# A change to a kernel

A Trainium2 kernel in raw Bass. Each change is traced through the code before it is run; then its result is given, and at the end why.

## The inputs

From the reference program:

~~~python
kernel_name = 'mk_decoder_preln_d2_seqx_r8_6da7cf'
~~~

The reference program's inputs, by name, type and shape:

~~~text
x: float32 [16, 128, 128]
ctx_1024: float32 [16, 128, 128]
L0_attn_mask: bool [256, 256]
L0_attn_Wq: float32 [128, 128]
L0_attn_Wk: float32 [128, 128]
L0_attn_Wv: float32 [128, 128]
L0_attn_Wout: float32 [128, 128]
L0_xattn_w_out: float32 [128, 128]
L0_xattn_b_out: float32 [128]
L0_ffn_W_exp: float32 [128, 512]
L0_ffn_b_exp: float32 [512]
L0_ffn_up_weights: float32 [9, 256, 2, 2]
L0_ffn_up_bias: float32 [512]
L0_ffn_down_weights: float32 [9, 256, 2, 2]
L0_ffn_W_con: float32 [512, 128]
L0_ffn_b_con: float32 [128]
L0_ffn_down_bias: float32 [128]
L1_attn_W_Q: float32 [512, 128]
L1_attn_W_K: float32 [512, 128]
L1_attn_W_V: float32 [512, 128]
L1_attn_W_g_w: float32 [512, 128]
L1_attn_W_g_b: float32 [512]
L1_attn_W_O: float32 [128, 512]
L1_attn_decay_log: float32 [8]
L1_xattn_Wq: float32 [128, 128]
L1_xattn_bq: float32 [128]
L1_xattn_Wk: float32 [128, 128]
L1_xattn_bk: float32 [128]
L1_xattn_Wv: float32 [128, 128]
L1_xattn_bv: float32 [128]
L1_xattn_Wo: float32 [128, 128]
L1_xattn_bo: float32 [128]
L1_ffn_Wr: float32 [128, 8]
L1_ffn_br: float32 [8]
L1_ffn_W1: float32 [8, 128, 512]
L1_ffn_b1: float32 [8, 512]
L1_ffn_W2: float32 [8, 512, 128]
L1_ffn_b2: float32 [8, 128]
~~~

## The kernel

This version passes the check below. Parts that the changes do not touch are left out, as marked.

~~~python
import numpy as np
from contextlib import ExitStack
import concourse.bass as bass
from concourse import mybir
FP32 = mybir.dt.float32
BF16 = mybir.dt.bfloat16
I32 = mybir.dt.int32
U32 = mybir.dt.uint32
ALU = mybir.AluOpType
ACT = mybir.ActivationFunctionType
AX = mybir.AxisListType
B = 16
T = 128
D = 128
EPS = 1e-5
G, J = 4, 4
DH = D // (G * J)
EARLY, LATE = slice(0, 12), slice(12, B)
class Core:
    def __init__(self, nc, ctx):
        self.nc, self.ctx = nc, ctx
# ... lines 22 to 24 left out
        self.rstd = self.sb("rstd", [T, B, 1])
        self.dev = self.sb("dev", [T, B])
        self.var = self.sb("var", [T, B])
# ... lines 28 to 31 left out
        self.ones = self.sb("ones", [128, 128])
# ... lines 33 to 35 left out
        self.bank = [ctx.enter_context(nc.psum_tensor(f"bank{i}", [128, 512], FP32)) for i in range(8)]
        self.layer_sems = []
    def sb(self, name, shape, dt=FP32):
        return self.ctx.enter_context(self.nc.sbuf_tensor(name, shape, dt))
# ... lines 40 to 54 left out
def variance(core, dve, seqs, s_var, n=0):
    st, mean, dev, var = core.stats[:, seqs, :], core.mean[:, seqs, 0], core.dev[:, seqs], core.var[:, seqs]
# ... lines 57 to 65 left out
def inverse_deviation(core, pool, seqs, s_var, s_rstd, n=0):
# ... lines 67 to 74 left out
class AttnMem:
    def __init__(self, core, part):
        def sb(name, shape, dt=FP32):
            return part.enter_context(core.nc.sbuf_tensor(name, shape, dt))
# ... lines 79 to 94 left out
        self.wq, self.wk, self.wv = (sb(f"at_{w}", [D, D]) for w in ("wq", "wk", "wv"))
        self.ctx = sb("at_ctx", [T, B, D])
        self.bias = sb("at_bias", [T, D])
Q = 4
K_SLOTS = 3
GROUPS = B // Q
V = 2 * B
LO, HI = 5, 4
def spin(core, pe, bank, n):
    for _ in range(n):
        pe.matmul(bank[:, 0:128], core.ident_b[:, :], core.ident_b[:, :], start=True, stop=True)
# ... lines 106 to 133 left out
def attention(core, m, f, lin, a, sems, then):
# ... lines 135 to 139 left out
     col_made, biased, up_done, gelu_done, down_done, ff_done, ff_stat) = sems.at
# ... lines 141 to 145 left out
    scale = float(DH) ** -0.5
    SELF, CROSS = range(GROUPS), range(GROUPS, 2 * GROUPS)
# ... lines 148 to 185 left out
        for dst, src in ((lin.gap, "c_gap"), (lin.tri, "c_tri"), (lin.gate_bias, "gate_bias_col")):
# ... lines 187 to 202 left out
        for dst, src in ((lin.wq, "lin_WqT"), (lin.wk, "lin_WkT"), (lin.wv, "lin_WvT"), (lin.wg, "lin_WgT")):
# ... lines 204 to 225 left out
    def gpsimd(pool):
        def inverse(vg):
            seqs = slice(Q * (vg % GROUPS), Q * (vg % GROUPS) + Q)
            pool.wait_ge(varied, 6 * (vg + 1))
            pool.tensor_tensor(core.var[:, seqs], core.var[:, seqs], core.eps[:, seqs], ALU.add).then_inc(rstd, 1)
            pool.wait_ge(rstd, 3 * vg + 1)
            pool.tensor_tensor(core.rstd[:, seqs, 0], core.var[:, seqs], core.neg_half[:, seqs], ALU.pow)\
                .then_inc(rstd, 1)
            pool.wait_ge(rstd, 3 * vg + 2)
            pool.tensor_tensor(m.shift[:, seqs], m.neg_mean[:, seqs], core.rstd[:, seqs, 0], ALU.mult)\
                .then_inc(rstd, 1)
# ... lines 237 to 243 left out
        def residual(g):
            seqs = slice(Q * (g % GROUPS), Q * (g % GROUPS) + Q)
# ... lines 246 to 249 left out
        def values(g):
            seqs = slice(Q * (g - GROUPS), Q * (g - GROUPS) + Q)
# ... lines 252 to 255 left out
        def fold(step):
# ... lines 257 to 268 left out
            else:
                pool.wait_ge(folded, step)
                dst, one, two = fold_views(row, f.part, forward=not down)
                pool.tensor_tensor(dst, one, two, ALU.add).then_inc(folded, 1)
        def fold_bias(stage):
            row, w, n = (f.bias_lo, f.w_lo, stage) if stage < LO else (f.bias_hi, f.w_hi, stage - LO)
            part = f.part_lo if stage < LO else f.part_hi
# ... lines 276 to 282 left out
            dst, one, two = fold_views(row, part, forward=True)
# ... lines 284 to 340 left out
    def scalar(act):
        def normalise(s):
# ... lines 343 to 347 left out
            act.activation(m.n[:, g % 2, s % Q, :], core.x[:, b, :], ACT.Identity,
                           bias=m.shift[:, b:b + 1], scale=core.rstd[:, b, :]).then_inc(normed, 1)
        def copy_round(r):
# ... lines 351 to 363 left out
            else:
                if kind == "k" and g >= 2:
                    act.wait_ge(k_made, Q * (g - 1))
                dst = m.kT if kind == "k" else m.q
# ... lines 368 to 375 left out
        def copy_mix(i):
            cols = slice(0 if i - 1 < V else 2, 3 if i >= 2 else 2)
# ... lines 378 to 429 left out
    def vector(dve):
        def vary(vg):
            seqs = slice(Q * (vg % GROUPS), Q * (vg % GROUPS) + Q)
            st, dev, var = core.stats[:, seqs, :], core.dev[:, seqs], core.var[:, seqs]
# ... lines 434 to 493 left out
        ones = m.v[:, :, :, :, :].rearrange("p s b h w -> p (s b h w)")\
# ... lines 495 to 731 left out
class FoldMem:
    def __init__(self, core, part):
        sb = core.sb
        def sb_part(name, shape):
            return part.enter_context(core.nc.sbuf_tensor(name, shape, FP32))
# ... lines 737 to 743 left out
        self.part = sb_part("fo_part", [D, 2, H3])
# ... lines 745 to 761 left out
class LinMem:
    def __init__(self, core):
        sb = core.sb
        self.wq, self.wk, self.wv, self.wg = (sb(f"li_{w}", [D, C4 * 128]) for w in ("wq", "wk", "wv", "wg"))
        self.wo = sb("li_wo", [128, C4, D])
        self.gate_bias = sb("li_gate_bias", [128, C4])
        self.decay = sb("li_decay", [T, H4])
        self.gap = sb("li_gap", [T, T])
        self.tri = sb("li_tri", [T, T])
        self.mask = sb("li_mask", [T, H4, T])
        self.loaded = core.keep_sem("li_loaded")
# ... lines 773 to 786 stand in the diff
        self.iota = sb("au_iota", [128, T])
        self.ctx = sb("au_ctx", [T, 2, Q, D])
        self.loaded, self.zeroed, self.scaled = core.sems("ac", "loaded zeroed scaled")
        self.ctx_loaded = core.sems("ac", "ctx_loaded0 ctx_loaded1")
    def load_ctx(self, sp, a, g):
# ... lines 792 to 798 stand in the diff
        sp.dma_start(self.out_bias[:, :], a["L1_xattn_bo"].partition_broadcast(T)).then_inc(self.loaded, 16)
        self.load_ctx(sp, a, 0)
        self.load_ctx(sp, a, 1)
        sp.wait_ge(self.zeroed, 3)
        for dst, src in zip(self.bias, ("L1_xattn_bq", "L1_xattn_bk", "L1_xattn_bv")):
            for i in range(Q):
                sp.dma_start(dst[0:1, i, :], a[src].unsqueeze(0)).then_inc(self.loaded, 16)
    def make_constants(self, pool):
        for t in self.bias:
            pool.memset(t[:, :, :], 0.0).then_inc(self.zeroed, 1)
# ... lines 809 to 816 stand in the diff
     clipped, raised, tanhed, v_copied, zeroed, phi_done, a_done, decayed, num_done, den_done, inv_done,
     y_done, y_turned, gated, out_done, x_done) = core.sems(
        "li",
# ... lines 820 to 833 stand in the diff
    bank_a, bank_num = core.bank[4:6], (core.bank[1], core.bank[7])
    bank_y, bank_z = bank_num
    ro_var, ro_rstd = then.s_var, then.s_rstd
    half = H4 // 2
# ... lines 838 to 853 stand in the diff
    exp_k, exp_q = sb("li_exp_k", [128, C4, T]), sb("li_exp_q", [128, C4, T])
    phi_k = sb("li_phi_k", [128, C4, T])
    phi_q = sb("li_phi_q", [128, C4, T])
    v = sb("li_v", [T, H4, V1])
    tanh = sb("li_tanh", [128, C4, T])
    am = sb("li_am", [T, H4, T])
    den, inv = sb("li_den", [T, H4]), sb("li_inv", [T, H4])
# ... lines 861 to 873 stand in the diff
    lag = sb("au_lag", [128, HALVES, 8])
    w, w_tot, w_inv = sb("au_w", [128, HALVES, TOP]), sb("au_w_tot", [128, HALVES]), sb("au_w_inv", [128, HALVES])
# ... lines 876 to 893 stand in the diff
        normalise(core, dve, n[:, :], 0).then_inc(normed, 1)
    def vector(dve):
        def prepare(b):
            dve.wait_ge(turned, b)
            normalise(core, dve, n[:, :], b).then_inc(normed, 1)
# ... lines 899 to 912 left out
        def divide(b):
# ... lines 914 to 919 left out
            dve.reciprocal(inv[:, :], den[:, :]).then_inc(inv_done, 1)
# ... lines 921 to 932 left out
        def finish(b):
# ... lines 934 to 936 left out
            dve.bn_stats(core.stats[:, b, :], core.x[:, b, :]).then_inc(stat, 1)
        def step(b, first=False, left=2):
# ... lines 939 to 955 left out
        dve.wait_ge(s_rstd, 2 * groups)
        step(0, first=True)
        with dve.Fori(1, B - 2) as b:
            step(b)
        dve.wait_ge(stat, EARLY.stop)
        variance(core, dve, EARLY, au_early)
        step(B - 2, left=1)
        def au_prepare(g, par):
            for i in range(Q):
# ... lines 965 to 983 stand in the diff
        gate(B - 2)
        decay(B - 1)
        finish(B - 2)
        divide(B - 1)
        gate(B - 1)
        finish(B - 1)
        dve.wait_ge(stat, B)
        variance(core, dve, LATE, au_var)
        au_prepare(1, 1)
        dve.wait_ge(au_rstd, 2)
# ... lines 994 to 1000 stand in the diff
            dve.wait_ge(corr_copied, i + 1)
            dve.max(top_v[:, i, :], corr[:, i, :]).then_inc(top, 1)
        dve.wait_ge(top, HALVES)
        for i in range(HALVES):
            dve.max_index(top_i[:, i, :], top_v[:, i, :], corr[:, i, :]).then_inc(idx, 1)
        dve.tensor_tensor(w[:, :, :], top_v[:, :, 0:TOP], top_v[:, :, 0:1].to_broadcast([128, HALVES, TOP]),
                          ALU.subtract).then_inc(coded, 1)
        dve.wait_ge(idx, HALVES)
        dve.tensor_copy(lag[:, :, :], top_i[:, :, :]).then_inc(coded, 1)
        dve.wait_ge(w_exp, 1)
        dve.tensor_reduce(w_tot[:, :], w[:, :, :], AX.X, ALU.add).then_inc(w_sum, 1)
        dve.wait_ge(w_sum, 1)
        dve.reciprocal(w_inv[:, :], w_tot[:, :]).then_inc(w_sum, 1)
        dve.wait_ge(w_sum, 2)
        dve.tensor_tensor(w[:, :, :], w[:, :, :], w_inv[:, :].unsqueeze(2).to_broadcast([128, HALVES, TOP]),
                          ALU.mult).then_inc(w_sum, 1)
        dve.wait_ge(w_sum, 3)
        dve.wait_ge(coded, 2)
        for i in range(HALVES):
            for k in range(TOP):
                dve.tensor_scalar(pick[:, i, k, :], iota[:, :], lag[:, i, k:k + 1], w[:, i, k:k + 1],
                                  ALU.is_equal, ALU.mult).then_inc(kernels, 1)
        count = HALVES * TOP
        for step in (2, 1):
            dve.wait_ge(kernels, count)
# ... lines 1026 to 1037 stand in the diff
                              core.x[:, Q * g:Q * g + Q, :], ALU.add).then_inc(au_x_done, 1)
# ... lines 1039 to 1051 stand in the diff
            variance(core, dve, four_seqs(g), ro_var, g)
            if g >= 1:
                then.dve_prepare(dve, g - 1)
        then.dve_prepare(dve, groups - 1)
    def gpsimd(pool):
        au.make_constants(pool)
        inverse_deviation(core, pool, EARLY, au_early, au_early_rstd)
# ... lines 1059 to 1080 stand in the diff
    def act_turn(act, b, bank=bank_k):
        act.wait_ge(turned, b + 1)
        act.activation(nT[:, :], bank[:, 0:T], ACT.Copy).then_inc(n_copied, 1)
    def scalar(act):
        def turn(b):
            act_turn(act, b, bank_v)
        def features(b):
            for i, (proj, bank, clip, ex) in enumerate(((k_proj, bank_k, clip_k, exp_k),
                                                        (q_proj, bank_q, clip_q, exp_q))):
                act.wait_ge(proj, b + 1)
                act.activation(clip[:, :, :], by_chunk(bank[:, :]), ACT.Relu, scale=-1.0)\
                    .then_inc(clipped, 1)
                act.wait_ge(clipped, 2 * b + i + 1)
                act.activation(ex[:, :, :], clip[:, :, :], ACT.Exp, scale=-1.0).then_inc(raised, 1)
        def values(b, first=False):
# ... lines 1096 to 1098 left out
            act.activation(v[:, :, 0:K4], bank_v[:, :].rearrange("p (h w) -> p h w", h=H4), ACT.Copy)\
                .then_inc(v_copied, 1)
        def gates(b, first=False):
# ... lines 1102 to 1104 left out
            for c in range(C4):
                ins = act.activation(tanh[:, c, :], bank_g[:, c * T:(c + 1) * T], ACT.Tanh,
                                     bias=m.gate_bias[:, c:c + 1], scale=0.5)
            ins.then_inc(tanhed, 1)
        features(0)
        values(0, first=True)
        turn(1)
        gates(0, first=True)
        with act.Fori(1, B - 1) as b:
            features(b)
            values(b)
            turn(b + 1)
            gates(b)
# ... lines 1118 to 1140 stand in the diff
        act.wait_ge(k_turned, 1)
        act.activation(kern_t[:, :], core.bank[4][:, 0:BH], ACT.Copy).then_inc(k_copied, 1)
        for r in range(2):
# ... lines 1144 to 1159 stand in the diff
        mm.then_inc(proj, 1)
    def pe_turn(pe):
        pe.wait_ge(normed, 1)
        pe.transpose(bank_k[:, 0:T], n[:, :], core.ident[:, :]).then_inc(turned, 1)
    def pe_keys(pe):
        pe.wait_ge(m.loaded, 80)
        pe.wait_ge(n_copied, 1)
        pe_project(pe, m.wk, bank_k, k_proj)
    def pe_queries(pe):
        pe_project(pe, m.wq, bank_q, q_proj)
    def pe_values_and_gate(pe):
        pe.matmul(bank_v[:, :], nT[:, :], m.wv[:, :], start=True, stop=True).then_inc(v_proj, 1)
        pe_project(pe, m.wg, bank_g, gate_proj)
    def tensor(pe):
        def turn(b):
            pe.wait_ge(v_copied, b)
            pe.wait_ge(normed, b + 1)
            pe.transpose(bank_v[:, 0:T], n[:, :], core.ident[:, :]).then_inc(turned, 1)
# ... lines 1178 to 1181 left out
        def project_v(b):
            pe.matmul(bank_v[:, :], nT[:, :], m.wv[:, :], start=True, stop=True).then_inc(v_proj, 1)
# ... lines 1184 to 1194 left out
        def numerator(b, first=False):
            pe.wait_ge(v_copied, b + 1)
# ... lines 1197 to 1217 left out
        def step(b, first=False, left=2):
# ... lines 1219 to 1223 left out
            numerator(b, first)
# ... lines 1225 to 1229 left out
                turn(b + 2)
        turn(1)
        step(0, first=True)
        with pe.Fori(1, B - 2) as b:
            step(b)
# ... lines 1235 to 1295 stand in the diff
        pe.wait_ge(kernels, 5)
        spin(core, pe, core.bank[7], 14)
        pe.wait_ge(kernels, HALVES * TOP + 2)
        for i in range(HALVES):
            mm = pe.transpose(core.bank[4][:, i * 128:(i + 1) * 128], pick[:, i, 0, :], core.ident[:, :])
# ... lines 1301 to 1334 stand in the diff
    programs.pe_turn, programs.pe_keys, programs.pe_queries = pe_turn, pe_keys, pe_queries
    programs.pe_values_and_gate = pe_values_and_gate
    return programs
E6 = 8
H6 = 512
# ... lines 1340 to 1357 left out
class RouteMem:
    def __init__(self, core):
        sb = core.sb
        self.wr, self.br = sb("ro_wr", [D, E6]), sb("ro_br", [T, E6])
        self.iota = sb("ro_iota", [T, E6])
# ... lines 1363 to 1367 left out
        self.place = sb("ro_place", [128, 3])
# ... lines 1369 to 1372 left out
        self.loaded, = core.sems("rc", "loaded")
    def load(self, sp, a):
        for dst, src in ((self.wr, a["L1_ffn_Wr"]), (self.br, a["L1_ffn_br"].partition_broadcast(T)),
# ... lines 1376 to 1379 left out
            sp.dma_start(dst[:, :], src).then_inc(self.loaded, 16)
        sp.dma_start(self.trial_bits[:, :, :].rearrange("t i e -> t (i e)"),
                     a["c_trial_bits"].partition_broadcast(T)).then_inc(self.loaded, 16)
        sp.dma_start(self.b1[:, :, :], a["moe_b1_col"].rearrange("p (e c) -> p e c", e=E6)).then_inc(self.loaded, 16)
        sp.dma_start(self.b2[:, :, :].rearrange("p e d -> p (e d)"),
                     a["L1_ffn_b2"].rearrange("e d -> (e d)").partition_broadcast(T)).then_inc(self.loaded, 16)
def experts(core, m, a, out, ctx, sems):
    nc = core.nc
    groups = B // Q
# ... lines 1389 to 1391 left out
    wr, br, iota, trial_bits, same, earlier, lanes, lane, place, kinds, spare, b1, b2 = (
        m.wr, m.br, m.iota, m.trial_bits, m.same, m.earlier, m.lanes, m.lane, m.place, m.kinds, m.spare, m.b1, m.b2)
    (made, s_var, s_rstd, normed, turned, n_copied, step, levelled, summed, slotted, slots_turned, split,
     coded, stored) = core.sems(
# ... lines 1396 to 1403 left out
    bank_n, bank_l, bank_c, bank_v = core.bank[4:6], core.bank[6], core.bank[3], core.bank[7]
    bank_x, bank_up, bank_y, bank_m = core.bank[0], core.bank[1:3], core.bank[5:8], core.bank[3:5]
# ... lines 1406 to 1417 left out
    def sb(name, shape, dt=FP32):
        return ctx.enter_context(nc.sbuf_tensor(name, shape, dt))
    n, nT = sb("mo_n", [T, B, ROW]), sb("mo_nT", [D, 2, Q * T])
# ... lines 1421 to 1435 left out
    part = sb("mo_part", [128, 2, T])
# ... lines 1437 to 1458 left out
    def fetch(eng, g):
        seqs = slice(Q * g, Q * g + Q)
# ... lines 1461 to 1525 left out
    def scalar(act):
# ... lines 1527 to 1534 left out
        def copy_x(e):
            act.wait_ge(*x_turned(e + 1))
            first, count = (0, 3) if e % 2 == 0 else (3, 2)
            act.activation(xT[:, e // 2 % 2, first * 128:(first + count) * 128], bank_x[:, 0:count * 128],
                           ACT.Copy).then_inc(x_copied.sem, 1)
        def bias(e):
# ... lines 1541 to 1543 left out
            for r, (tile, at, _) in enumerate(places(e)):
                ins = act.activation(gb2[at, e % 2, r, :], b2[at, e, :], ACT.Copy,
                                     scale=rows[at, e // 2, tile, D + e:D + e + 1])
# ... lines 1547 to 1549 left out
        for e in range(E6):
            for c in range(CH6):
                act.wait_ge(*up_done(CH6 * e + c + 1))
                act.activation(h[:, c, 0:width(e)], bank_up[c % 2][:, 0:width(e)], ACT.Silu,
                               bias=b1[:, e, c:c + 1]).then_inc(silu_done.sem, 1)
# ... lines 1555 to 1564 left out
    def pe_turn(pe, g):
        pe.wait_ge(normed, Q * (g + 1))
        if g >= 2:
            pe.wait_ge(n_copied, g - 1)
        for i in range(Q):
            mm = pe.transpose(bank_n[g % 2][:, i * T:(i + 1) * T], n[:, Q * g + i, 0:D], core.ident[:, :])
        mm.then_inc(turned, 1)
    def tensor(pe):
# ... lines 1573 to 1611 left out
        def mapping(e):
            pair, odd = divmod(e, 2)
# ... lines 1614 to 1629 left out
        def turn_x(e):
            pe.wait_ge(x_in[e], 48 if e % 2 == 0 else 32)
            first, count = (0, 3) if e % 2 == 0 else (3, 2)
# ... lines 1633 to 1677 left out
    def vector(dve):
        steps = 0
        def done(ins):
# ... lines 1681 to 1685 left out
        for dst, src in ((lanes_b, lanes), (same_b, same), (earlier_b, earlier), (spare_b, spare)):
# ... lines 1687 to 1702 left out
        second = done(dve.tensor_tensor(tmp[:, :, :], tmp[:, :, :], per_token(red[:, :]), ALU.is_equal))
# ... lines 1704 to 1708 left out
        inverse = done(dve.reciprocal(tot[:, :], tot[:, :]))
# ... lines 1710 to 1712 left out
        scaled = done(dve.tensor_tensor(ex[:, :, :], ex[:, :, :], per_token(tot[:, :]), ALU.mult))
# ... lines 1714 to 1720 left out
        for i in range(ROUNDS):
# ... lines 1722 to 1733 left out
            last = done(dve.scalar_tensor_tensor(
# ... lines 1735 to 1755 left out
        dve.tensor_tensor(slots[:, :], part[:, 0, :], part[:, 1, :], ALU.add).then_inc(slotted, 1)
# ... lines 1757 to 1772 left out
        for k in range(3):
            dve.tensor_scalar(codes[:, k, 0, :, :], hi[:, :, :], float(k), lane[:, 0:1],
                              ALU.is_equal, ALU.mult).then_inc(coded, 1)
            dve.scalar_tensor_tensor(out=codes[:, k, 1, :, :].rearrange("t b e -> t (b e)"), in0=flat(hi),
                                     scalar=float(k), in1=kind[0][:, :], op0=ALU.is_equal, op1=ALU.mult)\
                .then_inc(coded, 1)
        dve.wait_ge(*cast(4))
        def mark(e):
            if e >= 2:
                dve.wait_ge(*mapped(e - 1))
            for k in range(2):
                seqs = slice(B // 2 * k, B // 2 * k + B // 2)
# ... lines 1785 to 1787 left out
        def index(e):
            pair, odd = divmod(e, 2)
# ... lines 1790 to 1801 left out
        def gate(e):
            dve.wait_ge(*down_done(e + 1))
            dve.wait_ge(*biased(e + 1))
# ... lines 1805 to 1819 left out
        for g in range(groups):
            seqs = slice(Q * g, Q * g + Q)
# ... lines 1822 to 1829 left out
    programs.dve_prepare, programs.pe_turn, programs.pool_first = dve_prepare, pe_turn, pool_first
    return programs
def decoder(nc, a, out):
    with ExitStack() as ctx:
        core = Core(nc, ctx)
        lin = LinMem(core)
        with ExitStack() as part:
            f = FoldMem(core, part)
            m = AttnMem(core, part)
# ... lines 1839 to 1845 stand in the diff
        first = attention(core, m, f, lin, a, sems, second)
        with nc.Block() as block:
            @block.sync
            def _(sp):
                first.sync(sp)
                second.sync(sp)
                third.sync(sp)
            @block.gpsimd
            def _(pool):
                first.gpsimd(pool)
                second.gpsimd(pool)
# ... lines 1857 to 1863 left out
            def _(dve):
                first.vector(dve)
                second.vector(dve)
                third.vector(dve)
            @block.tensor
            def _(pe):
                first.tensor(pe)
                second.tensor(pe)
                third.tensor(pe)
def _constants():
    p = np.arange(128)
    c = {"c_ident": np.eye(128, dtype=np.float32)}
    c["c_mask_j"] = (p[:, None] // DH % J == np.arange(J)).astype(np.float32)
# ... lines 1877 to 1885 stand in the diff
    odd = row % 2
    c["c_place"] = np.stack([64 * odd, np.where(odd, 64 + REST, CAP), np.where(odd, 64 - REST, 4 * B * T)], axis=1)\
        .astype(np.float32)
    unused = p % 64 >= REST
    number = np.cumsum(unused) - 1 + SPARE * np.arange(PAIRS)[:, None]
    c["c_spare"] = np.stack([np.broadcast_to(T * unused, number.shape), number * unused], axis=1)        .reshape(2 * PAIRS, 128).T.astype(np.float32)
    fill, seq = 2 + np.arange(B * E6) % E6, np.arange(B * E6) // E6
    c["c_kinds"] = np.concatenate([seq + B * fill, -B * fill, B * (1 - fill)]).astype(np.float32)
    same = row[:, None] == row[None, :]
    c["c_same"] = same.astype(np.float32)
# ... lines 1896 to 1914 left out
def _butterfly_bias(w, high):
    n, parts = (1 << HI, 1 << LO) if high else (1 << LO, 1 << HI)
    pair, part = np.arange(n // 2), np.arange(parts)
# ... lines 1918 to 1926 left out
    return np.ascontiguousarray(np.concatenate(out, axis=1))
# ... lines 1928 to 1960 left out
~~~

## The check

Each version is built for the chip and then run in the instruction-level simulator with its race detector on. The run must end, and the outputs must be finite and agree with the reference within bounds. A version can fail by a data race, a semaphore race, a deadlock, NaN or inf, wrong values, a read of memory that it has not written, or a refusal by the build. The simulator fills memory that was never written with NaN and refuses most reads of bytes that still belong to an earlier tile.

## Change 1, to the kernel above

~~~diff
--- before.py
+++ after.py
@@ -773,14 +773,13 @@
 NH5 = 16
 D5 = D // NH5
 TOP = 4
-COS, SIN, CAS, SAC = range(4)
+REAL, CORR, CROSS, EVEN, ODD, BACK, TURNED = range(7)
 BH = B * NH5
 HALVES = BH // 128
 class AutoMem:
     def __init__(self, core):
         sb = core.sb
-        self.dft = sb("au_dft", [T, 4, T])
-        self.inv = sb("au_inv", [T, T])
+        self.dft = sb("au_dft", [T, 7, T])
         self.wq, self.wk, self.wv, self.wo = (sb(f"au_{w}", [D, D]) for w in ("wq", "wk", "wv", "wo"))
         self.bias = [sb(f"au_bias_{w}", [T, Q, D]) for w in ("q", "k", "v")]
         self.out_bias = sb("au_out_bias", [T, D])
@@ -792,7 +791,7 @@
         sp.dma_start(self.ctx[:, g % 2, :, :], a["ctx_1024"][Q * g:Q * g + Q].rearrange("b t d -> t b d"))\
             .then_inc(self.ctx_loaded[g % 2], 16)
     def load(self, sp, a):
-        sp.dma_start(self.dft[:, :, :], a["c_dft"].rearrange("p (k t) -> p k t", k=4)).then_inc(self.loaded, 16)
+        sp.dma_start(self.dft[:, :, :], a["c_dft"].rearrange("p (k t) -> p k t", k=7)).then_inc(self.loaded, 16)
         for dst, src in ((self.wq, "auto_WqT"), (self.wk, "auto_WkT"), (self.wv, "auto_WvT"), (self.wo, "auto_WoT"),
                          (self.iota, "c_iota")):
             sp.dma_start(dst[:, :], a[src]).then_inc(self.loaded, 16)
@@ -809,8 +808,7 @@
         pool.wait_ge(self.loaded, 16 * (7 + 3 * Q))
         for t in self.bias:
             pool.tensor_scalar(t[0:1, :, :], t[0:1, :, :], float(T), None, ALU.mult).then_inc(self.scaled, 1)
-        pool.tensor_scalar(self.inv[:, :], self.dft[:, CAS, :], 1.0 / T, None, ALU.mult).then_inc(self.scaled, 1)
-        pool.wait_ge(self.scaled, 4)
+        pool.wait_ge(self.scaled, 3)
 def linear_and_correlation(core, m, au, ro, a, ctx, then):
     nc = core.nc
     (s_var, s_rstd, stat, au_early, au_early_rstd, normed, turned, n_copied, k_proj, q_proj, gate_proj, v_proj,
@@ -820,14 +818,14 @@
         "var rstd stat au_var au_rstd normed turned n_copied k_proj q_proj gate_proj v_proj clipped "
         "raised tanhed v_copied zeroed phi_done a_done decayed num_done den_done inv_done y_done y_turned "
         "gated out_done x_done")
-    (au_var, au_rstd, au_stat, au_normed, q_turned, c_turned, zq_copied, zc_copied, projected,
-     spectra, odd_done, even_done, diff_done, summed, corr_done, corr_copied, top, idx, coded, w_sum, w_exp,
-     kernels, k_turned, k_copied, k_spec, k_spec_copied, biased, y_cos_done, y_sin_done, conv_done, o_done,
+    (au_var, au_rstd, au_stat, au_normed, transformed, z_copied, projected, k_biased, q_biased, crossed,
+     paired, v_copied5, v_biased, summed, corr_done, corr_copied, top, idx, coded, w_sum, w_exp,
+     kernels, k_turned, k_copied, k_spec, k_spec_copied, biased, y_even_done, y_odd_done, o_done,
      o_copied, wo_done, au_x_done) = core.sems(
         "au",
-        "var rstd stat normed q_turned c_turned zq_copied zc_copied projected spectra "
-        "odd_done even_done diff_done summed corr_done corr_copied top idx coded w_sum w_exp kernels "
-        "k_turned k_copied k_spec k_spec_copied biased y_cos_done y_sin_done conv_done o_done o_copied "
+        "var rstd stat normed transformed z_copied projected k_biased q_biased crossed "
+        "paired v_copied v_biased summed corr_done corr_copied top idx coded w_sum w_exp kernels "
+        "k_turned k_copied k_spec k_spec_copied biased y_even_done y_odd_done o_done o_copied "
         "wo_done x_done")
     groups = B // Q
     bank_q, bank_k, bank_g, bank_v = core.bank[0], core.bank[6], core.bank[2], core.bank[3]
@@ -838,16 +836,16 @@
     V1 = K4 + 1
     def by_chunk(ap):
         return ap.rearrange("p (c t) -> p c t", c=C4)
-    dft, inv_dft, wq, wk, wv, wo, iota, cx = au.dft, au.inv, au.wq, au.wk, au.wv, au.wo, au.iota, au.ctx
+    dft, wq, wk, wv, wo, iota, cx = au.dft, au.wq, au.wk, au.wv, au.wo, au.iota, au.ctx
     bias, out_bias, ctx_loaded = au.bias, au.out_bias, au.ctx_loaded
-    bank_zq, bank_zc = core.bank[0], core.bank[6]
-    bank_qc, bank_qs, bank_ke, bank_ko = core.bank[2:6]
-    bank_vc, bank_vs = core.bank[1], core.bank[7]
+    bank_zz, bank_c = (core.bank[0], core.bank[6]), (core.bank[0], core.bank[6])
+    bank_kk, bank_qq = (core.bank[3], core.bank[7]), (core.bank[2], core.bank[1])
+    bank_x, bank_vv = core.bank[4], core.bank[5]
     def four(ap):
         return ap.rearrange("p (i d) -> p i d", i=Q)
     def sb(name, shape, dt=FP32):
         return ctx.enter_context(nc.sbuf_tensor(name, shape, dt))
-    y_cos, oT = sb("au_y", [T, B, D]), sb("au_oT", [D, 2, T])
+    y_even, oT = sb("au_y", [T, B, D]), sb("au_oT", [D, 2, 2 * T])
     n = sb("li_n", [T, D])
     nT = sb("li_nT", [D, T])
     clip_k, clip_q = sb("li_clip_k", [128, C4, T]), sb("li_clip_q", [128, C4, T])
@@ -861,13 +859,11 @@
     y = sb("li_y", [T, H4, K4])
     yT = sb("li_yT", [128, C4, T])
     n_au = sb("au_n", [T, 2, Q, D])
-    zq = sb("au_zq", [D, 2, 2, T])
-    zc = sb("au_zc", [D, 2, 2, T])
-    q_cas, q_sac = sb("au_q_cas", [T, Q, D]), sb("au_q_sac", [T, Q, D])
-    k_even = sb("au_k_even", [T, Q, D])
-    even, odd = sb("au_even", [T, 2, Q, D]), sb("au_odd", [T, 2, Q, D])
-    v_cos, v_sin = sb("au_v_cos", [T, B, D]), sb("au_v_sin", [T, B, D])
-    spec = sb("au_spec", [T, B, NH5])
+    z = sb("au_z", [D, 2, 2 * T])
+    q_sp, k_sp5 = sb("au_q_sp", [T, 2, Q, D]), sb("au_k_sp5", [T, 2, Q, D])
+    prod = sb("au_prod", [T, 2, 2, Q, D])
+    v_sp = sb("au_v_sp", [T, B, D])
+    spec = sb("au_spec", [T, 2, B, NH5])
     corr = sb("au_corr", [128, HALVES, T])
     top_v = sb("au_top_v", [128, HALVES, 8])
     top_i = sb("au_top_i", [128, HALVES, 8], U32)
@@ -876,18 +872,18 @@
     pick = sb("au_pick", [128, HALVES, TOP, T])
     kern_t = sb("au_kern_t", [T, BH])
     k_sp = sb("au_k_sp", [T, 2, B, NH5])
-    y_sin = sb("au_y_sin", [T, B, D])
-    def by_head(eng, y_cos, v, r, g, done):
+    y_odd = sb("au_y_odd", [T, B, D])
+    def by_head(eng, dst, r, g, done):
         seqs = slice(Q * g, Q * g + Q)
         k = k_sp[:, r, seqs, :].rearrange("p b h -> p (b h)").unsqueeze(2).to_broadcast([T, Q * NH5, D5])
-        eng.tensor_tensor(y_cos[:, seqs, :].rearrange("p i (h d) -> p (i h) d", d=D5),
-                          v[:, seqs, :].rearrange("p i (h d) -> p (i h) d", d=D5), k, ALU.mult)\
+        eng.tensor_tensor(dst[:, seqs, :].rearrange("p i (h d) -> p (i h) d", d=D5),
+                          v_sp[:, seqs, :].rearrange("p i (h d) -> p (i h) d", d=D5), k, ALU.mult)\
             .then_inc(done, 1)
     def sync(sp):
         au.load(sp, a)
         ro.load(sp, a)
         for g in range(2, groups):
-            sp.wait_ge(c_turned, Q * (g - 1))
+            sp.wait_ge(transformed, Q * (g - 1))
             au.load_ctx(sp, a, g)
     def dve_first(dve):
         dve.wait_ge(s_rstd, 2)
@@ -965,19 +961,20 @@
                 normalise(core, dve, n_au[:, par, i, :], Q * g + i).then_inc(au_normed, 1)
         def correlate(g, par):
             dve.wait_ge(projected, Q * (g + 1))
-            for dst, bank, b in ((q_cas[:, :, :], bank_qc, bias[0]), (k_even[:, :, :], bank_ke, bias[1]),
-                                 (q_sac[:, :, :], bank_qs, bias[0])):
-                dve.tensor_tensor(dst, four(bank[:, :]), b[:, :, :], ALU.add).then_inc(spectra, 1)
-            dve.wait_ge(spectra, 5 * g + 3)
-            dve.tensor_tensor(odd[:, par, :, :], four(bank_ko[:, :]), q_sac[:, :, :], ALU.mult)\
-                .then_inc(odd_done, 1)
-            dve.tensor_tensor(v_cos[:, Q * g:Q * g + Q, :], four(bank_vc[:, :]), bias[2][:, :, :], ALU.add)\
-                .then_inc(spectra, 1)
-            dve.tensor_copy(v_sin[:, Q * g:Q * g + Q, :], four(bank_vs[:, :])).then_inc(spectra, 1)
+            if g >= 2:
+                dve.wait_ge(paired, g - 1)
+            dve.tensor_tensor(k_sp5[:, par, :, :], four(bank_kk[par][:, :]), bias[1][:, :, :], ALU.add)\
+                .then_inc(k_biased, 1)
+            dve.wait_ge(k_biased, g + 1)
+            dve.tensor_tensor(prod[:, par, 1, :, :], four(bank_x[:, :]), k_sp5[:, par, :, :], ALU.mult)\
+                .then_inc(crossed, 1)
+            dve.tensor_tensor(q_sp[:, par, :, :], four(bank_qq[par][:, :]), bias[0][:, :, :], ALU.add)\
+                .then_inc(q_biased, 1)
         def head_sums(g, par):
-            dve.wait_ge(diff_done, g + 1)
-            dve.tensor_reduce(spec[:, bass.ds(Q * g, Q), :],
-                              even[:, par, :, :].rearrange("p i (h d) -> p i h d", d=D5), AX.X, ALU.add)\
+            dve.wait_ge(crossed, g + 1)
+            dve.wait_ge(paired, g + 1)
+            dve.tensor_reduce(spec[:, :, Q * g:Q * g + Q, :].rearrange("p k i h -> p k (i h)"),
+                              prod[:, par, :, :, :].rearrange("p k i (h d) -> p k (i h) d", d=D5), AX.X, ALU.add)\
                 .then_inc(summed, 1)
         dve.wait_ge(au_early_rstd, 2)
         au_prepare(0, 0)
@@ -994,7 +991,7 @@
         for g in range(groups):
             correlate(g, g % 2)
             if g + 2 < groups:
-                dve.wait_ge(q_turned, Q * (g + 1))
+                dve.wait_ge(transformed, Q * (g + 1))
                 au_prepare(g + 2, g % 2)
             head_sums(g, g % 2)
         for i in range(HALVES):
@@ -1026,12 +1023,6 @@
             dve.tensor_tensor(pick[:, :, 0:step, :], pick[:, :, 0:step, :], pick[:, :, step:2 * step, :],
                               ALU.add).then_inc(kernels, 1)
             count += 1
-        def convolve(g):
-            seqs = slice(Q * g, Q * g + Q)
-            dve.wait_ge(y_cos_done, g + 1)
-            dve.wait_ge(y_sin_done, g + 1)
-            dve.tensor_tensor(y_cos[:, seqs, :], y_cos[:, seqs, :], y_sin[:, seqs, :], ALU.add)\
-                .then_inc(conv_done, 1)
         def au_finish(g):
             dve.wait_ge(wo_done, Q * (g + 1))
             dve.tensor_tensor(core.x[:, Q * g:Q * g + Q, :], four(core.bank[2 + g % 2][:, :]),
@@ -1039,13 +1030,11 @@
             dve.wait_ge(au_x_done, g + 1)
             for b in range(Q * g, Q * g + Q):
                 dve.bn_stats(core.stats[:, b, :], core.x[:, b, :]).then_inc(au_stat, 1)
-        dve.wait_ge(k_spec_copied, 2)
+        dve.wait_ge(k_spec_copied, 1)
+        dve.wait_ge(v_biased, groups)
+        for g in range(groups):
+            by_head(dve, y_even, 0, g, y_even_done)
         dve.wait_ge(biased, B)
-        by_head(dve, y_cos, v_cos, 0, 0, y_cos_done)
-        for g in range(1, groups):
-            by_head(dve, y_cos, v_cos, 0, g, y_cos_done)
-            convolve(g - 1)
-        convolve(groups - 1)
         for g in range(groups):
             au_finish(g)
             dve.wait_ge(au_stat, Q * (g + 1))
@@ -1059,22 +1048,23 @@
         inverse_deviation(core, pool, LATE, au_var, au_rstd)
         for g in range(groups):
             par = g % 2
-            pool.wait_ge(spectra, 5 * g + 2)
+            pool.wait_ge(q_biased, g + 1)
             if g >= 2:
                 pool.wait_ge(summed, g - 1)
-            pool.tensor_tensor(even[:, par, :, :], q_cas[:, :, :], k_even[:, :, :], ALU.mult)\
-                .then_inc(even_done, 1)
-            pool.wait_ge(odd_done, g + 1)
-            pool.wait_ge(even_done, g + 1)
-            pool.tensor_tensor(even[:, par, :, :], even[:, par, :, :], odd[:, par, :, :], ALU.subtract)\
-                .then_inc(diff_done, 1)
+            pool.tensor_tensor(prod[:, par, 0, :, :], q_sp[:, par, :, :], k_sp5[:, par, :, :], ALU.mult)\
+                .then_inc(paired, 1)
+            pool.wait_ge(v_copied5, g + 1)
+            pool.tensor_tensor(v_sp[0:1, Q * g:Q * g + Q, :], v_sp[0:1, Q * g:Q * g + Q, :], bias[2][0:1, :, :],
+                               ALU.add).then_inc(v_biased, 1)
         pool.wait_ge(au_normed, B)
         with pool.Fori(0, B) as b:
             pool.tensor_tensor(core.x[:, b, :], core.x[:, b, :], out_bias[:, :], ALU.add).then_inc(biased, 1)
         pool.wait_ge(k_spec_copied, 2)
+        pool.wait_ge(v_biased, groups)
         for g in range(groups):
-            by_head(pool, y_sin, v_sin, 1, g, y_sin_done)
-        pool.wait_ge(conv_done, groups)
+            by_head(pool, y_odd, 1, g, y_odd_done)
+        pool.wait_ge(y_odd_done, groups)
+        pool.wait_ge(y_even_done, groups)
         then.pool_first(pool)
         for g in range(groups):
             inverse_deviation(core, pool, four_seqs(g), ro_var, ro_rstd, g)
@@ -1118,23 +1108,22 @@
         features(B - 1)
         values(B - 1)
         gates(B - 1)
-        def copy_transforms(b, par, reused=True):
-            act.wait_ge(q_turned, b + 1)
-            if reused:
+        def copy_transforms(b):
+            act.wait_ge(transformed, b + 1)
+            if b >= 2:
                 act.wait_ge(projected, b - 1)
-            act.activation(zq[:, par, :, :], bank_zq[:, 0:2 * T].rearrange("p (k t) -> p k t", k=2),
-                           ACT.Copy).then_inc(zq_copied, 1)
-            act.wait_ge(c_turned, b + 1)
-            act.activation(zc[:, par, :, :], bank_zc[:, 0:2 * T].rearrange("p (k t) -> p k t", k=2),
-                           ACT.Copy).then_inc(zc_copied, 1)
-        for par in range(2):
-            copy_transforms(par, par, reused=False)
-        with act.Fori(1, B // 2) as i:
-            for par in range(2):
-                copy_transforms(2 * i + par, par)
+            act.activation(z[:, b % 2, :], bank_zz[b % 2][:, 0:2 * T], ACT.Copy).then_inc(z_copied, 1)
+        def copy_values(g):
+            act.wait_ge(projected, Q * (g + 1))
+            act.activation(v_sp[:, Q * g:Q * g + Q, :], four(bank_vv[:, :]), ACT.Copy).then_inc(v_copied5, 1)
+        for b in range(B):
+            copy_transforms(b)
+            if b and b % Q == 0:
+                copy_values(b // Q - 1)
+        copy_values(groups - 1)
         for i in range(HALVES):
             act.wait_ge(corr_done, i + 1)
-            act.activation(corr[:, i, :], core.bank[i][:, 0:T], ACT.Copy, scale=1.0 / D5)\
+            act.activation(corr[:, i, :], bank_c[i][:, 0:T], ACT.Copy, scale=1.0 / D5)\
                 .then_inc(corr_copied, 1)
         act.wait_ge(coded, 1)
         act.activation(w[:, :, :], w[:, :, :], ACT.Exp).then_inc(w_exp, 1)
@@ -1144,16 +1133,13 @@
             act.wait_ge(k_spec, r + 1)
             act.activation(k_sp[:, r, :, :], core.bank[5 + r][:, 0:BH].rearrange("p (b h) -> p b h", b=B),
                            ACT.Copy).then_inc(k_spec_copied, 1)
-        def copy_o(b, par, reused=True):
-            act.wait_ge(o_done, b + 1)
-            if reused:
-                act.wait_ge(wo_done, b - 1)
-            act.activation(oT[:, par, :], core.bank[par][:, 0:T], ACT.Copy).then_inc(o_copied, 1)
-        for par in range(2):
-            copy_o(par, par, reused=False)
-        with act.Fori(1, B // 2) as i:
-            for par in range(2):
-                copy_o(2 * i + par, par)
+        def copy_o(i):
+            act.wait_ge(o_done, i + 1)
+            if i >= 2:
+                act.wait_ge(wo_done, 2 * (i - 1))
+            act.activation(oT[:, i % 2, :], core.bank[i % 2][:, 0:2 * T], ACT.Copy).then_inc(o_copied, 1)
+        for i in range(B // 2):
+            copy_o(i)
     def pe_project(pe, w, bank, proj):
         for c in range(C4):
             mm = pe.matmul(bank[:, c * T:(c + 1) * T], w[:, c * 128:(c + 1) * 128], nT[:, :], start=True, stop=True)
@@ -1235,61 +1221,78 @@
         step(B - 2, left=1)
         def transform(b):
             g, i = b // Q, b % Q
-            if b >= 1:
-                pe.wait_ge(zq_copied, b)
+            if b >= 2:
+                pe.wait_ge(z_copied, b - 1)
+            pe.wait_ge(ctx_loaded[g % 2], 16 * (g // 2 + 1))
+            pe.matmul(bank_zz[b % 2][:, T:2 * T], cx[:, g % 2, i, :], dft[:, REAL, :], start=True, stop=True)
             pe.wait_ge(au_normed, b + 1)
-            pe.matmul(bank_zq[:, 0:2 * T], n_au[:, g % 2, i, :],
-                      dft[:, CAS:SAC + 1, :].rearrange("p k t -> p (k t)"), start=True, stop=True)\
-                .then_inc(q_turned, 1)
-            if b >= 1:
-                pe.wait_ge(zc_copied, b)
-            pe.wait_ge(ctx_loaded[g % 2], 16 * (g // 2 + 1))
-            pe.matmul(bank_zc[:, 0:2 * T], cx[:, g % 2, i, :],
-                      dft[:, COS:SIN + 1, :].rearrange("p k t -> p (k t)"),
-                      start=True, stop=True).then_inc(c_turned, 1)
-        def project(b, first, last):
+            pe.matmul(bank_zz[b % 2][:, 0:T], n_au[:, g % 2, i, :], dft[:, REAL, :], start=True, stop=True)\
+                .then_inc(transformed, 1)
+        def project_kq5(b):
             g, i = b // Q, b % Q
             cols = slice(i * D, (i + 1) * D)
-            if first == 0:
-                pe.wait_ge(zq_copied, b + 1)
-                pe.wait_ge(zc_copied, b + 1)
-            for bank, z, wgt, reader, place in (
-                    (bank_qc, zq[:, b % 2, 0, :], wq, spectra, 5 * g - 4),
-                    (bank_ke, zc[:, b % 2, COS, :], wk, spectra, 5 * g - 3),
-                    (bank_qs, zq[:, b % 2, 1, :], wq, spectra, 5 * g - 2),
-                    (bank_ko, zc[:, b % 2, SIN, :], wk, odd_done, g),
-                    (bank_vc, zc[:, b % 2, COS, :], wv, spectra, 5 * g - 1),
-                    (bank_vs, zc[:, b % 2, SIN, :], wv, spectra, 5 * g))[first:last]:
-                if i == 0 and g >= 1:
-                    pe.wait_ge(reader, place)
-                mm = pe.matmul(bank[:, cols], z, wgt[:, :], start=True, stop=True)
-            if last == 6:
-                mm.then_inc(projected, 1)
+            pe.wait_ge(z_copied, b + 1)
+            if i == 0 and g >= 2:
+                pe.wait_ge(k_biased, g - 1)
+                pe.wait_ge(q_biased, g - 1)
+            pe.matmul(bank_kk[g % 2][:, cols], z[:, b % 2, T:2 * T], wk[:, :], start=True, stop=True)
+            pe.matmul(bank_qq[g % 2][:, cols], z[:, b % 2, 0:T], wq[:, :], start=True, stop=True)
+        def project_vx5(b):
+            g, i = b // Q, b % Q
+            cols = slice(i * D, (i + 1) * D)
+            if i == 0 and g >= 1:
+                pe.wait_ge(v_copied5, g)
+            pe.matmul(bank_vv[:, cols], z[:, b % 2, T:2 * T], wv[:, :], start=True, stop=True)
+            if i == 0 and g >= 1:
+                pe.wait_ge(crossed, g)
+            for r in range(2):
+                mm = pe.matmul(bank_x[64 * r:64 * r + 64, cols], z[:, b % 2, 64 - 64 * r:128 - 64 * r], wq[:, :],
+                               start=True, stop=True)
+            mm.then_inc(projected, 1)
         attend(B - 1)
         transform(0)
         out(B - 2)
         numerator(B - 1)
-        project(0, 0, 4)
+        project_kq5(0)
+        project_vx5(0)
         turn_y(B - 1)
         transform(1)
         out(B - 1)
-        project(1, 0, 4)
+        project_kq5(1)
+        project_vx5(1)
+        transform(2)
+        for b in range(2, Q):
+            transform(b + 1)
+            project_kq5(b)
+            project_vx5(b)
         pe.wait_ge(gated, B)
         pe.wait_ge(x_done, B)
-        project(0, 4, 6)
-        transform(2)
-        project(1, 4, 6)
-        for b in range(2, B):
-            if b + 1 < B:
-                transform(b + 1)
-            project(b, 0, 6)
+        for g in range(1, groups):
+            b = Q * g
+            project_kq5(b)
+            transform(b + 1)
+            project_kq5(b + 1)
+            project_vx5(b)
+            transform(b + 2)
+            project_vx5(b + 1)
+            project_kq5(b + 2)
+            transform(b + 3)
+            project_vx5(b + 2)
+            if b + Q < B:
+                transform(b + Q)
+            project_kq5(b + 3)
+            project_vx5(b + 3)
+        pe.wait_ge(z_copied, B)
         for i in range(HALVES):
             seqs = B // HALVES
             pe.wait_ge(summed, groups // HALVES * (i + 1))
-            pe.wait_ge(spectra, 5 * groups)
-            pe.matmul(core.bank[i][:, 0:T],
-                      spec[:, seqs * i:seqs * (i + 1), :].rearrange("p b h -> p (b h)"), inv_dft[:, :],
-                      start=True, stop=True).then_inc(corr_done, 1)
+            for k in range(2):
+                mm = pe.matmul(bank_c[i][:, 0:T],
+                               spec[:, k, seqs * i:seqs * (i + 1), :].rearrange("p b h -> p (b h)"),
+                               dft[:, CORR + k, :], start=(k == 0), stop=(k == 1))
+            mm.then_inc(corr_done, 1)
+            if i == 0:
+                pe.wait_ge(k_biased, groups)
             spin(core, pe, core.bank[7], 12)
         pe.wait_ge(kernels, 1)
         spin(core, pe, core.bank[7], 16)
@@ -1301,34 +1304,37 @@
         mm.then_inc(k_turned, 1)
         spin(core, pe, core.bank[7], 6)
         pe.wait_ge(k_copied, 1)
-        for r, k in enumerate((CAS, SAC)):
-            pe.matmul(core.bank[5 + r][:, 0:BH], dft[:, k, :], kern_t[:, :], start=True, stop=True)\
+        for r in range(2):
+            pe.matmul(core.bank[5 + r][:, 0:BH], dft[:, EVEN + r, :], kern_t[:, :], start=True, stop=True)\
                 .then_inc(k_spec, 1)
-        def inverse(b):
-            g, i = b // Q, b % Q
-            if i == 0:
-                pe.wait_ge(conv_done, g + 1)
-            if b >= 2:
-                pe.wait_ge(o_copied, b - 1)
-            pe.matmul(core.bank[b % 2][:, 0:T], y_cos[:, b, :], inv_dft[:, :], start=True, stop=True)\
-                .then_inc(o_done, 1)
-        def wo_out(b):
-            g, i = b // Q, b % Q
-            pe.wait_ge(o_copied, b + 1)
-            if i == 0 and g >= 2:
-                pe.wait_ge(au_x_done, g - 1)
-            pe.matmul(core.bank[2 + g % 2][:, i * D:(i + 1) * D], oT[:, b % 2, :], wo[:, :],
-                      start=True, stop=True).then_inc(wo_done, 1)
+        def inverse(p):
+            if p % 2 == 0:
+                pe.wait_ge(y_even_done, p // 2 + 1)
+                pe.wait_ge(y_odd_done, p // 2 + 1)
+            if p >= 2:
+                pe.wait_ge(o_copied, p - 1)
+            for i in range(2):
+                for k, y5 in enumerate((y_even, y_odd)):
+                    mm = pe.matmul(core.bank[p % 2][:, i * T:(i + 1) * T], y5[:, 2 * p + i, :], dft[:, BACK + k, :],
+                                   start=(k == 0), stop=(k == 1))
+            mm.then_inc(o_done, 1)
+        def wo_out(p):
+            pe.wait_ge(o_copied, p + 1)
+            for b in (2 * p, 2 * p + 1):
+                g, i = b // Q, b % Q
+                if i == 0 and g >= 2:
+                    pe.wait_ge(au_x_done, g - 1)
+                pe.matmul(core.bank[2 + g % 2][:, i * D:(i + 1) * D], oT[:, p % 2, (b % 2) * T:(b % 2 + 1) * T],
+                          wo[:, :], start=True, stop=True).then_inc(wo_done, 1)
         spin(core, pe, core.bank[7], 16)
-        pe.wait_ge(y_cos_done, 2)
-        spin(core, pe, core.bank[7], 8)
+        pe.wait_ge(y_even_done, 1)
+        spin(core, pe, core.bank[7], 4)
         inverse(0)
-        for b in range(B):
-            if b + 1 < B:
-                inverse(b + 1)
-            wo_out(b)
-            if b == B - 3:
-                then.pe_turn(pe, 0)
+        for p in range(B // 2):
+            if p + 1 < B // 2:
+                inverse(p + 1)
+            wo_out(p)
+        then.pe_turn(pe, 0)
     programs = Programs(sync, gpsimd, scalar, vector, tensor)
     programs.s_var, programs.s_rstd = s_var, s_rstd
     programs.dve_first, programs.act_turn = dve_first, act_turn
@@ -1839,7 +1845,7 @@
         au, ro = AutoMem(core), RouteMem(core)
         sems = AttnSems(core)
         with ExitStack() as part:
-            part.enter_context(nc.sbuf_tensor("last_y", [T, B * D + 2 * T], FP32))
+            part.enter_context(nc.sbuf_tensor("last_y", [T, B * D + 4 * T], FP32))
             third = experts(core, ro, a, out, part, sems)
         with ExitStack() as part:
             second = linear_and_correlation(core, lin, au, ro, a, part, third)
@@ -1877,9 +1883,18 @@
     gap = p[None, :] - p[:, None]
     c["c_gap"] = np.maximum(gap, 0).astype(np.float32)
     c["c_tri"] = (gap >= 0).astype(np.float32)
-    angle = 2 * np.pi * (p[:, None] * p[None, :] % T) / T
+    freq, second = p % 64 + 64 * (p == 64), p >= 64
+    angle = 2 * np.pi * (freq[:, None] * p[None, :] % T) / T
     cos, sin = np.cos(angle), np.sin(angle)
-    c["c_dft"] = np.concatenate([cos, sin, cos + sin, cos - sin], axis=1).astype(np.float32)
+    sin[[0, 64]] = 0
+    weight = np.where((p == 0) | (p == 64), 1.0, 2.0)[:, None] / T
+    imaginary = ((p > 64)[:, None] * np.ones(T)).astype(bool)
+    back = weight * np.where(imaginary, sin, cos)
+    turned = weight * np.where(second[:, None], -cos, sin)
+    turned[64] = 0
+    c["c_dft"] = np.concatenate([np.where(imaginary, sin, cos).T, weight * cos,
+                                 weight * np.where(second[:, None], -sin, sin), cos.T, sin.T, back, turned],
+                                axis=1).astype(np.float32)
     c["c_iota"] = np.tile(p.astype(np.float32), (128, 1))
     c["c_expert"] = (np.arange(E6) - E6).astype(np.float32)
     row = p % E6
~~~

### Trace

1. Hunks, in order.
- `dft` becomes `[T,7,T]` and `au_inv` goes: 5T floats become 7T. The load uses `k=7`.
- `make_constants`: the `inv` product goes, and `scaled` waits for 3.
- Semaphores are renamed. Banks: zz and c are (0,6), kk (3,7), qq (2,1), x 4, vv 5.
- SBUF: `oT` is doubled. `z`, `q_sp`, `k_sp5`, `prod`, `v_sp` and a two-part `spec` replace the old set. `y_odd` stands where `y_sin` stood, last in the part.
- `by_head`, `sync`, `correlate` and `head_sums` are rewritten, and `convolve` goes.
- Pool: one product per group, a row-0 bias for v, `y_odd`, and waits on `y_odd_done` and `y_even_done`.
- Act: `copy_transforms`, `copy_values`, paired `copy_o`.
- PE: `transform`, `project_kq5`, `project_vx5`, a two-term correlation, and a two-term `inverse`.
- `last_y` grows to `B * D + 4 * T`. The host builds seven matrices.

2. Is the packed spectrum correct? Rows 0..64 hold cosines and rows 65..127 sines of `p-64`. `prod[0]` gives QrKr below and QiKi above, weighted by cos. `bank_x` partitions 0..63 hold columns 64..127 of z (Qi) and partitions 64..127 hold columns 0..63 (Qr). `prod[1]` is then QiKr with +sin and QrKi with -sin. The old `(Qr+Qi)Kr-(Qr-Qi)Ki` times cas gives the same terms. Rows 0 and 64 of sin are zero, so the bias missing from `bank_x` is multiplied by zero.

3. Is the roll sign kept? Old: VrKc cos + ViKc sin - ViKs cos + VrKs sin. New `back` gives the first two, and `turned` gives sin on Vr and -cos on Vi. They are equal. The weights 1/T and 2/T replace the two halves. `EVEN + r` is 3, 4; `CORR + k` is 1, 2; `BACK + k` is 5, 6. The row-0 biases scaled by T are right, since row 0 sums ones.

4. Operands. `bank_x[64*r:64*r+64]` starts a column tile at 0 or 64 and lhsT has 64 columns, which is legal. The DVE product takes one PSUM and one SBUF input. Pool touches SBUF only. The reduce reads `p k (i h) d`, four dimensions, and writes `p k (i h)`.

5. z and zz run by hand. transform(2) waits `z_copied` 1, which frees bank 0. Act copy 2 waits `projected` 1, given by vx5(0). In the `range(2, Q)` loop, b=3 runs transform(4), which needs `au_normed` 5. DVE gives that in `au_prepare(1, 1)`, after `finish(B - 1)`, whose PE work `out(B-1)` is already issued. There is no cycle. At g=1, kq5(5) waits `z_copied` 6: copy 5 needs `projected` 4, met. transform(8) waits `ctx_loaded[0]` 32; SP waits `transformed` 4, met. At g=3, kq5(15) waits 16: copy 15 needs `projected` 14, given by vx5(13).

6. The other banks. g=1 writes banks 7 and 1 after `gated` B and `x_done` B. g=2 rewrites banks 3 and 2 after `k_biased` and `q_biased` 1. Bank 4 waits `crossed` g and bank 5 `v_copied5` g. The correlation waits `z_copied` B for banks 0 and 6, and the spin on bank 7 waits `k_biased` 4. Each guard names the reader of its bank.

7. Products. `k_sp5[par]` is rewritten after `paired` g-1, and Pool rewrites `prod[par, 0]` after `summed` g-1. `head_sums` waits `crossed` and `paired` g+1. Pool's g=2 wait `v_copied5` 3 needs transform(12), hence `au_prepare(3, 1)`, which comes after `correlate(1)`. It completes.

8. The moved read in `transform`. The old order was `wait_ge(au_normed, b + 1)` and then any matmul. `au_normed` follows `au_early_rstd`, which Pool increments after `pool.wait_ge(self.loaded, 16 * (7 + 3 * Q))`, so it covered `dft`. Now transform(0) waits only `ctx_loaded[0]` 16, and then the first matmul reads `dft[:, REAL, :]`. Who orders the `dft` load before it? That load increments `au.loaded`; `ctx_loaded` counts a different DMA, issued later. The Trainium skill's DMA page says that two DMAs through one queue are not ordered at completion and that only the full count proves landing. By that, a later DMA's semaphore likely proves nothing here.

9. Does an earlier PE wait carry it? `pe.wait_ge(m.loaded, 80)` is the linear block's. `attend(B - 1)` needs features that DVE makes in its steps, before DVE's `wait_ge(au_early_rstd, 2)`. `decay(B - 1)` stands after that wait, but PE needs it only in `numerator(B - 1)`, after transform(0). The bodies of `attend` and `step` are left out, but no printed line there waits on `au.loaded`. By the printed lines the read looks unordered with the DMA write, although in time the load is probably long over.

10. Lifetime of `y_odd`. Formerly `inverse` read only `y_cos`, held clear by `last_y`, and `y_sin` was dead at `conv_done`. Now PE reads `y_odd[:, 2 * p + i, :]` through p=7, after Pool has passed `y_odd_done` and `y_even_done` and run `then.pool_first`. `y_odd` is the last tensor of the part, at roughly 77 to 85 KB from its base, while `last_y` covers only `y_even` (8 KB) and `oT` (2 KB). `experts` starts from the same base with `n`, `nT`, `xT`, `rows`, `h` and more. Its full size and the waits of its loads are left out, so an overlap is possible but not proved. `y_even` and `oT` fill exactly 2048+512 floats, so those are safe.

11. Remaining places. `copy_o` waits `wo_done` 2(i-1), the two outputs of pair i-2. `inverse(p)` waits `o_copied` p-1. `wo_out` at g=2 waits `au_x_done` 1. SBUF of this part shrinks from 35 KB to 28 KB in the replaced set. AutoMem grows by 1 KB, and its neighbours cannot be summed.

12. Weighing. Arithmetic, banks and counts hold. Two accesses have lost their order: the `dft` read before `au_normed`, met first and present on every schedule, and the late read of `y_odd` outside the reserved span. Both are data races. What speaks for a pass is a detector that orders one queue's DMAs and an experts part that stays below `y_odd`. The forecast is a data race, first at the first matmul of transform(0).

Verdict before the run: it fails with a data race (chance of passing: 38 in 100).

### Result

The version passed the check. It also gave the right result on a Trainium2 chip.

## Why change 1 passed

A near version failed with a data race:

~~~text
RaceCondition: Single-core race (core 0)
WRITE(mo_n) without proper synchronization with prior op READ(au_oT) which is PE instruction #2795, but this WRITE is only synchronized with PE instructions through #2784.
Prior Instruction I-6129 :  PE Matmult wait:S[au_o_copied]>=6 out=[dt.float32@bank2_set+256:[[512, 128], [1, 128]]] in=[dt.float32@au_wo_set:[[128, 128], [1, 128]], dt.float32@au_oT_set+256:[[512, 128], [1, 128]]] start_tensor_calc=True stop_tensor_calc=True tile_size=(128, 128) tile_position=(0, 0)  update:S[au_wo_done]++1
[cut]
~~~

From that version to this one:

~~~diff
--- before.py
+++ after.py
@@ -1846,5 +1846,5 @@
         sems = AttnSems(core)
         with ExitStack() as part:
-            part.enter_context(nc.sbuf_tensor("last_y", [T, B * D + 2 * T], FP32))
+            part.enter_context(nc.sbuf_tensor("last_y", [T, B * D + 4 * T], FP32))
             third = experts(core, ro, a, out, part, sems)
         with ExitStack() as part:
~~~

The riskiest place is the doubled `oT = sb(..., [D, 2, 2 * T])`. `y_even` takes 2048 floats per partition and `oT` 512, so 2560 must stay clear of the experts part, whose space starts at the same base. `"last_y", [T, B * D + 4 * T]` reserves 2048 + 512 = 2560.

The near version reserved 2304. `mo_n`, likely the next tensor, then began on `oT[:, 1, :]`. Its message names that half: `au_oT_set+256`, read by a matmul into `bank2_set+256` that waits `au_o_copied` 6. That is `wo_out(5)`, b = 10. The `mo_n` write is likely `dve_prepare`, which follows `au_finish(g)` and its `wo_done` wait for the groups finished so far. It was ordered only through PE #2784, before #2795. Per the message, such a write needs a wait covering the last read of the bytes; the larger span removes the overlap instead.

`z`, `v_sp` and the banks are guarded by `z_copied`, `projected`, `crossed`, `v_copied5`, `v_biased`, `k_biased` and `q_biased`. At group 0, banks 3 and 2 are safe because `z_copied` 1 comes after Act's `values(B - 1)` and `gates(B - 1)`.

No printed line makes PE wait on `au.loaded` before `dft[:, REAL, :]`. The run reports no race there, but why is not shown.

The trace in hindsight. Steps 8 and 9 led to the forecast. Step 8 noted that "the first matmul reads `dft[:, REAL, :]`", step 9 called that read unordered, and step 12 turned the missing direct wait into a data race "present on every schedule". Its DMA rule is wider than the skill page, which also says that each SDMA engine's increment lands only after every earlier write from that engine. What it assumed is that the checker applies that rule to two loads issued in order on SP, `dft` before `load_ctx(sp, a, 0)`. Queue order in the checker, or an order in unprinted lines, are both possible; neither is shown. The one correct chip run shows no harm in that run, and does not prove the order.

Step 10 did reach the real hazard and computed 2048+512 correctly, closing `y_even` and `oT`. It also raised `y_odd`, and step 12 promoted that to "Two accesses have lost their order", although step 10 had called it "possible but not proved". No overlap was reported.

Step 6 started its bank check at g=1 and skipped the first use of banks 3 and 2; Act's program order before `copy_transforms(0)` closes it. The other recounted numbers hold.

To carry over. When a change enlarges a buffer at the start of a region that a later phase reuses, add up the reserved span against every buffer still read while that phase begins. A missing direct wait between a DMA load and a moved read should be weighed as a risk, not as a certain report by the checker.
